# A change to a kernel

A Trainium2 kernel in raw Bass. Each change is traced through the code before it is run; then its result is given, and at the end why.

## The inputs

From the reference program:

~~~python
kernel_name = 'mk_gnn_resnorm_d4_gnn_r16_92e58b'
~~~

The reference program's inputs, by name, type and shape:

~~~text
x: float32 [12500, 64]
src: int32 [400000]
dst: int32 [400000]
edge_type_2: int32 [400000]
edge_weight: float32 [400000]
edge_weight_n2: float32 [400000]
L0_gnn_relation_emb: float32 [2, 64]
L0_gnn_att_w: float32 [128, 1]
L0_gnn_att_b: float32 [1]
L0_gnn_W_w: float32 [64, 64]
L0_gnn_W_b: float32 [64]
L1_gnn_W: float32 [64, 64]
L1_gnn_b: float32 [64]
~~~

## The kernel

This version passes the check below. Parts that the changes do not touch are left out, as marked.

~~~python
import concourse.bass as bass
from concourse import mybir
from concourse.alu_op_type import AluOpType as ALU
from contextlib import ExitStack
F32, I32, I16, BF16 = mybir.dt.float32, mybir.dt.int32, mybir.dt.int16, mybir.dt.bfloat16
ACT = mybir.ActivationFunctionType
AX = mybir.AxisListType
ds = bass.ds
P = 128
N, F, E = 12500, 64, 400000
C = E // P
GC = 5
NG = C // GC
Q = 125
CQ = C // Q
HQ = CQ // GC
GE = GC * P
T = (N + P - 1) // P
NP = T * P
LAST = N - (T - 1) * P
BT_ = 7
NB = T // BT_
BN = BT_ * P
KEYS = 2 * NP
ROWS = KEYS + P
EPS = 1e-5
NTAB = 3
XW = F + 1
CD = 1350
NT = (C - CD) // GC
G0 = CD // GC
D = 5
DT = D * T
WD = 64
WC = 96
FAR = 65536.0
NOWHERE = 1048576.0
R = 6
OHR = 3
BR = 10
PSD = 3
FZ = 4
C0 = 1000
G00 = C0 // GC
NT0 = NG - G00
MSGS = 2
IDXS = 4
UZ = 5
PARTS = [(0, 200, (5,), 4), (200, 300, (3, 2), 4), (300, 500, (2, 2, 1), 4), (500, 700, (1, 1, 1, 1, 1), 3),
         (700, 1050, (1, 1, 1, 1, 1), 4), (1050, CD, (1, 1, 1, 1, 1), D)]
BLOCKS = [(g + sum(parts[:i]), k) for a, b, parts, _ in PARTS for g in range(a, b, GC) for i, k in enumerate(parts)]
NBLK = len(BLOCKS)
BLOCK_OF = [b for b, (_, k) in enumerate(BLOCKS) for _ in range(k)]
def rows_of(c):
    return next((d for _, b, _, d in PARTS if c < b), WD)
ROWS_OF = [rows_of(c) for c, _ in BLOCKS]
NB0 = BLOCK_OF[C0 - 1] + 1
def segments(blocks_n, width):
    first, base = [], None
    for b in range(blocks_n):
        at = N * (BLOCKS[b][0] / C) ** 2
        if base is None or at - base > width - D - 6:
            first.append(b)
            base = at
    return first + [blocks_n], [s for s, (a, z) in enumerate(zip(first, first[1:] + [blocks_n])) for _ in range(a, z)]
SEGS, SEG_OF = segments(NBLK, WC)
NSEG = len(SEGS) - 1
SEGS0, SEG_OF0 = segments(NB0, WD)
NS0 = len(SEGS0) - 1
def slots(seg_of, block_cost, zone_cost, zones_per, slots_n, first):
    blocks_n, segs_n = len(seg_of), seg_of[-1] + 1
    per = (sum(block_cost) + segs_n * zones_per * zone_cost) / (slots_n - 6 - first)
    blocks, zones = [0], [0]
    b = z = 0
    spent = 0.0
    for n in range(slots_n):
        due = per * (n + 1 - first)
        while spent < due and z < segs_n * zones_per and b and z < zones_per * (seg_of[b - 1] + 1) and \
                (b == blocks_n or seg_of[b] != seg_of[b - 1]) and b == blocks[-1]:
            z += 1
            spent += zone_cost
        while spent < due and b < blocks_n and (b == 0 or seg_of[b] == seg_of[b - 1] or
                                                (z == zones_per * seg_of[b] and b == blocks[-1])):
            b += 1
            spent += block_cost[b - 1]
        blocks.append(b)
        zones.append(z)
    assert b == blocks_n and z == segs_n * zones_per
    return blocks, zones
BLOCK_END, ZONE_END = slots(SEG_OF, [max(0.17 * k * d, 0.1 * k * d + 0.16 * d) for (_, k), d in zip(BLOCKS, ROWS_OF)],
                            25.0 / FZ, FZ, NT, 0)
NU = -(-T // 4)
BLOCK0_END, ZONE0_END = slots(SEG_OF0, [0.13 * k * d + 0.24 * d for (_, k), d in zip(BLOCKS[:NB0], ROWS_OF)],
                              11.0, NU // UZ, NT0, 8)
def gathered(l, n):
    per_layer = (NT - n % R + R - 1) // R
    return (l * per_layer + n // R + 1) * 16 * GC
def padded(n):
    return -(-n // 8) * 8
ND, ND0, NTT = padded(NBLK), padded(NB0), padded(NT)
NCB = CD - C0
XB_AT = [min(n for n in range(NT0) if BLOCK0_END[n + 1] > SEGS0[s_]) for s_ in range(NS0)]
def landed(n):
    return [16 * (1 + len(range(k, n, NTAB))) for k in range(NTAB)]
def xw_loads(n):
    return 16 * sum(GC if G00 + m < G0 else 1 for m in range(n % 2, n + 1, 2))
SLICES = [(0, 32), (32, 64), (64, 84), (84, T)]
ZONES = [(0, 25), (25, 50), (50, 74), (74, T)]
def program(nc, x, src, dst, edge_type_2, edge_weight, edge_weight_n2, rel, att_w, att_b, W0, b0, W1, b1, out):
    ctx = ExitStack()
    with ctx:
        def sb(name, shape, dt=F32):
            return ctx.enter_context(nc.sbuf_tensor(name, shape, dt))
        def sem(name):
            return ctx.enter_context(nc.semaphore(name))
        tables = [nc.dram_tensor(f"table{k}", (ROWS, F), F32, kind="Internal").ap() for k in range(NTAB)]
        xt = [nc.dram_tensor(f"xt{l}", (NP, F), F32, kind="Internal").ap() for l in range(3)]
        key_rows = nc.dram_tensor("key_rows", (NG, GE), I16, kind="Internal").ap()
        cmin_d = nc.dram_tensor("cmin_d", (1, C), I32, kind="Internal").ap()
        base_d = nc.dram_tensor("base_d", (1, C), F32, kind="Internal").ap()
        bad_d = nc.dram_tensor("bad_d", (E,), F32, kind="Internal").ap()
        nbad_d = nc.dram_tensor("nbad_d", (1, 4 * NG), I32, kind="Internal").ap()
        nq_d = nc.dram_tensor("nq_d", (1, Q), F32, kind="Internal").ap()
        w_d = nc.dram_tensor("w_d", (2, P, C), F32, kind="Internal").ap()
        src_i = sb("src_i", [P, C], I32)
        dst_l = sb("dst_l", [P, C])
        big = sb("big", [P, 2 * CQ * P + 2 * C])
        y = big[:, 0:2 * CQ * P]
        w1_c, w12_c = (big[:, 2 * CQ * P + k * C:2 * CQ * P + (k + 1) * C] for k in range(2))
        dinfo = sb("dinfo", [1, ND + ND0 + NTT + 32 + 32 + padded(NCB)], I16)
        xs = sb("xs", [P, T * XW])
        acc = sb("acc", [P, NP])
        arena = sb("arena", [P, 11700])
        key_f = arena[:, 0:C]
        same = arena[:, 3125:3765].bitcast(BF16)
        oh = arena[:, 3765:4085].bitcast(BF16)
# ... lines 137 to 149 left out
        GW = GC * XW
        gbuf = arena[:, 0:R * GW]
        OW = GC * WD
# ... lines 153 to 172 left out
        zero_c = sb("zero_c", [P, 1])
# ... lines 174 to 210 left out
        segb0, boff0 = (arena[0:1, rows0 + k * ND0:rows0 + k * ND0 + NB0] for k in range(2))
        gmin = arena[0:1, rows0 + 2 * ND0:rows0 + 2 * ND0 + NT]
        rows1 = rows0 + 2 * ND0 + NTT
        sbase, sbase0 = arena[0:1, rows1:rows1 + NSEG], arena[0:1, rows1 + 32:rows1 + 32 + NS0]
        nq_row = stat[0:1, 0:Q]
        offs_i, offs0_i, cols_i, bases_i, bases0_i, cbase_i = (
            dinfo[:, sum(m[:k]):sum(m[:k + 1])] for m in [(ND, ND0, NTT, 32, 32, padded(NCB))] for k in range(6))
        si = y[:, 0:CD].bitcast(I32)
        badr = r_src
        kd = dst_l[:, 0:CD]
        nslo = src_i[:, 0:CD].bitcast(F32)
        nkt = key_f[:, 0:C0]
        dense = big[:, 0:WC * T]
        w_l = w12_c
        win = big[:, 0:2 * WD * T]
        stage = [big[:, 2 * CQ * P + p * NTAB * BN:2 * CQ * P + (p + 1) * NTAB * BN] for p in range(2)]
        ps = ctx.enter_context(nc.psum_tensor("ps", [P, 4096], F32))
        BK = 512
        ps_bt = ps[0:WD, 0:GE]
        ps_m = ps[:, 2 * BK:2 * BK + GC * F]
        ps_pair = [ps[:, (3 + 2 * p) * BK:(5 + 2 * p) * BK] for p in range(2)]
        ps_tr0 = [ps[:, (3 + p) * BK:(4 + p) * BK] for p in range(2)]
        ps_s = [ps[:, (5 + p) * BK:(6 + p) * BK] for p in range(2)]
        ps_d = [ps[:, k * BK:k * BK + DT] for k in range(PSD)]
        ps_w = [ps[:, (3 + p) * BK:(3 + p) * BK + WD] for p in range(2)]
        ps_f = ps[:, 5 * BK:5 * BK + WC]
        ps_x = ps[:, 6 * BK:6 * BK + P]
        iota_p = ps[:, 7 * BK:7 * BK + DT]
        ps_T = ps[0:F, 0:BN]
        ps_B = [ps[:, (2 + p) * BK:(2 + p) * BK + BT_ * F] for p in range(2)]
# ... lines 241 to 271 left out
        flush_done, cleared, f_add = ([sem(f"{n}{l}") for l in range(3)] for n in ("flush_done", "cleared", "f_add"))
# ... lines 273 to 275 left out
        lo_step = sem("lo_step")
# ... lines 277 to 284 left out
        block = ctx.enter_context(nc.Block())
        def wait_alone(eng, sem_, value):
            eng.wait_ge(sem_, value)
            if not isinstance(value, int):
                eng.sem_inc(passed, 1)
        class Row:
            def __init__(self, eng, nm, row, most):
                self.eng, self.row, self.most = eng, row, most
                self.r = [eng.alloc_register(f"{nm}{k}") for k in range(8)]
            def value(self, i):
                if i % 8 == 0:
                    self.eng.load(self.r, self.row[:, i:i + 8])
                return self.eng.snap(self.r[i % 8], min_val=0, max_val=self.most)
        class Fix:
            def __init__(self, eng, nm):
                self.eng = eng
                self.r = [eng.alloc_register(f"{nm}{k}") for k in range(4)]
                self.n = eng.alloc_register(f"{nm}_n")
            def total(self):
                self.eng.load(self.r, tot_i[0:1, 0:4])
                return self.eng.snap(self.r[0], min_val=0, max_val=E)
            def group(self, g):
                self.eng.load(self.r, badg[:, ds(g * 4, 4)])
                return self.eng.snap(self.r[0], min_val=0, max_val=GE)
            def next(self):
                self.eng.reg_add(self.n, self.n, 1)
                return self.eng.snap(self.n, min_val=1, max_val=3 * C)
        x3 = xs[:, :].rearrange("p (j f) -> p j f", f=XW)
        def bc(ap, n, m):
            return ap.unsqueeze(2).to_broadcast([ap.shape[0], n, m])
        def columns(a):
            return a.rearrange("p (q t) -> p t q", t=CQ)
# ... lines 317 to 319 left out
        def ps_tr(b):
            return ps[:, (b % 4) * BK:(b % 4) * BK + 4 * Q].rearrange("p (t q) -> p t q", q=Q)
        def evacuated(b):
            return [(b + 1) // 2, b // 2]
        def evacuate(eng, copy, which, b0, b1):
            for b in range(b0, b1):
                if b % 2 == which:
                    a, t, n = batches[b]
                    eng.wait_ge(tr_done, b + 1)
                    copy(columns(lists[a][1][:, :])[:, t:t + n, :], ps_tr(b)[:, 0:n, :]).then_inc(ev[which], 1)
# ... lines 330 to 332 left out
            def rows(a):
                return a.rearrange("(q e) -> q e", q=Q)
# ... lines 335 to 547 left out
        def _(act):
# ... lines 549 to 557 left out
            def codes(i):
                if i >= BR // GC:
                    act.wait_ge(blk0_sum, BLOCK_OF[(i - BR // GC) * GC + GC - 1] + 1)
                r = i * GC % BR
                for k in range(GC):
                    ins = act.activation(lo0[:, (r + k) * 2 * P:(r + k + 1) * 2 * P], iota2[:, :], ACT.Abs,
                                         bias=nkt[:, i * GC + k:i * GC + k + 1])
                ins.then_inc(lo0_step, 1)
                act.wait_ge(lo0_step, i + 1)
                at = lo0[:, r * 2 * P:(r + GC) * 2 * P]
                act.activation(at, at, ACT.Relu, bias=1.0, scale=-1.0).then_inc(lo0_done, 1)
            def codes_up_to(i, added):
                while i < C0 // GC and (i < BR // GC or BLOCK_OF[(i - BR // GC) * GC + GC - 1] < added):
                    codes(i)
                    i += 1
                return i
            def turned(u):
                act.wait_ge(at_ps, u + 1)
                if u >= 2:
                    act.wait_ge(s_sum, u - 1)
                w = min(4, T - u % NU * 4) * P
                act.copy(at_sb[u % 2][:, 0:w], ps_tr0[u % 2][:, 0:w]).then_inc(at_done, 1)
            def zone_clear0(z):
                i = z % (NU // UZ) * UZ * 4
                at = win[:, i * P:min(i + UZ * 4, T) * P]
                act.copy(at, zero_c[:, :].to_broadcast([P, at.shape[1]])).then_inc(cleared0, 1)
            code = 0
            for n in range(NT0):
# ... lines 586 to 588 left out
                kw = rows_of((G00 + n) * GC)
                act.copy(bts[0:kw, :], ps_bt[0:kw, :]).then_inc(bts_done, 1)
                for z in range(ZONE0_END[n], ZONE0_END[n + 1]):
                    for u in range(z * UZ, (z + 1) * UZ):
# ... lines 593 to 604 left out
                o = n % MSGS * GC * F
                act.copy(msg[:, o:o + GC * F], ps_m).then_inc(msg_done, 1)
            for t in range(2):
                act.wait_ge(att_z, 1)
                act.activation(att[:, t * T:(t + 1) * T], zatt[:, :], ACT.Sigmoid,
                               bias=relc[:, t:t + 1]).then_inc(att_c, 1)
            for b in range(NB):
                act.wait_ge(zt_ps[0], b + 1)
                act.copy(zT[0], ps_T).then_inc(zt_sb[0], 1)
                act.wait_ge(hb_done, b + 1)
                act.activation(hb, hb, ACT.Tanh).then_inc(th_done, 1)
            def square(k, b):
                act.wait_ge(cen_done, k * NB + b + 1)
                if b >= 2:
                    act.wait_ge(var_done, k * NB + b - 1)
                act.activation(squares[k][b % 2], y[:, b * BT_ * F:(b + 1) * BT_ * F], ACT.Square).then_inc(sq_done, 1)
            def root(k):
                act.wait_ge(var_done, (k + 1) * NB)
                act.activation(stat[:, T:2 * T], stat[:, T:2 * T], ACT.Sqrt, bias=epsc[:, 0:1],
                               scale=1.0 / F).then_inc(sd_done, 1)
            for b in range(NB):
                square(0, b)
            root(0)
            def clear(s_, l):
                for z, (lo, hi) in enumerate(ZONES):
                    act.wait_ge(flush_done[l], s_ * FZ + z + 1)
                    act.copy(dense[:, lo * WC:hi * WC],
                             zero_c[:, :].to_broadcast([P, (hi - lo) * WC])).then_inc(cleared[l], 1)
            steps = 0
            for l in range(3):
                weight = [None, w_l, w_l][l]
                lo_l = los.bitcast(BF16) if l == 0 else los
                if l:
                    act.wait_ge(w_back, l * 16)
                cleared_s = 0
                for i in range(CD // GC):
                    while cleared_s < NSEG - 1 and i > -(-BLOCKS[SEGS[cleared_s + 1]][0] // GC):
                        clear(cleared_s, l)
                        cleared_s += 1
                    if i >= BR // GC:
                        act.wait_ge(blk_sum[l], BLOCK_OF[(i - BR // GC) * GC + GC - 1] + 1)
                    if i >= 1:
                        act.wait_ge(lo_done[l], i)
                    o = (i * GC % BR) * P
                    for k in range(GC):
                        ins = act.activation(lo_d[:, k * P:(k + 1) * P], iota_f[:, 0:P], ACT.Abs,
                                             bias=nslo[:, i * GC + k:i * GC + k + 1])
                    ins.then_inc(lo_step, 1)
                    steps += 1
                    act.wait_ge(lo_step, steps)
                    if weight is None:
                        act.activation(lo_l[:, o:o + GC * P], lo_d, ACT.Relu, bias=1.0,
                                       scale=-1.0).then_inc(lo_done[l], 1)
                        continue
                    act.activation(lo_d, lo_d, ACT.Relu, bias=1.0, scale=-1.0).then_inc(lo_step, 1)
                    steps += 1
                    act.wait_ge(lo_step, steps)
                    for k in range(GC):
                        ins = act.mul(lo_l[:, o + k * P:o + (k + 1) * P], lo_d[:, k * P:(k + 1) * P],
                                      weight[:, i * GC + k:i * GC + k + 1])
                    ins.then_inc(lo_done[l], 1)
                for s_ in range(cleared_s, NSEG):
                    clear(s_, l)
                for b in range(NB + 1):
                    if l == 0 and b < NB:
                        act.wait_ge(zt_ps[1], b + 1)
                        if b:
                            act.wait_ge(b_done[1], b)
                        act.copy(zT[1], ps_T).then_inc(zt_sb[1], 1)
                    if b:
                        square(l + 1, b - 1)
                root(l + 1)
        @block.tensor
        def _(pe):
            pe.wait_ge(const_done, 4)
            for b, (a, t, n) in enumerate(batches):
# ... lines 681 to 686 left out
                for k in range(n):
                    last = pe.transpose(ps_tr(b)[:, k, :], lists[a][0][:, (t + k) * P:(t + k + 1) * P],
                                        ident[0:Q, 0:Q])
                last.then_inc(tr_done, 1)
            pe.wait_ge(ld_c, 7 * 16)
            for k in range(2):
                last = pe.transpose(ps_O[0][0:F, k * F:(k + 1) * F], w_in[:, k * F:(k + 1) * F], ident[0:F, 0:F])
            last.then_inc(wt_ps, 1)
            pe.wait_ge(ev[0], evacuated(len(batches))[0])
            pe.wait_ge(ev[1], evacuated(len(batches))[1])
            pe.wait_ge(wt_done, 2)
            def block_sums0(b):
# ... lines 699 to 707 left out
                for k in range(parts):
                    r = (c + k) % BR
                    for t in range(2):
                        q = (r * 2 + t) * P
                        last = pe.matmul(ps_pair[b % 2][:, t * BK:t * BK + w], lo0[:, q:q + P],
                                         blk0[:, r * DT:r * DT + w], start=(k == 0), stop=(k == parts - 1),
                                         skip_group_check=True)
                last.then_inc(blk0_sum, 1)
            def turn(u):
                s_, i = u // NU, u % NU
                if i == 0:
                    pe.wait_ge(d0_add, SEGS0[s_ + 1])
                if u >= 2:
                    pe.wait_ge(at_done, u - 1)
                for k in range(min(4, T - 4 * i)):
                    last = pe.transpose(ps_tr0[u % 2][:, k * P:(k + 1) * P], win_x[:, 4 * i + k, :], ident[:, :])
                last.then_inc(at_ps, 1)
            def key_sums(u):
                s_, i = u // NU, u % NU
                pe.wait_ge(at_done, u + 1)
                if i == 0:
                    pe.wait_ge(xb_in[s_ % 2], (s_ // 2 + 1) * 32)
                if u >= 2:
                    pe.wait_ge(s_add, u - 1)
                for k in range(min(4, T - 4 * i)):
                    last = pe.matmul(ps_s[u % 2][:, k * P:(k + 1) * P], at_sb[u % 2][:, k * P:(k + 1) * P], xb[s_ % 2],
                                     start=True, stop=True)
                last.then_inc(s_sum, 1)
# ... lines 736 to 763 left out
            with pe.If(fix.total() > 0):
                pe.wait_ge(f0_row, 16)
                pe.reg_mov(fix.n, 0)
                with pe.Fori(0, NG) as g:
                    with pe.If(fix.group(g) > 0):
                        with pe.Fori(0, GC):
                            wait_alone(pe, f0_same, fix.next())
                            pe.matmul(ps_x[:, 0:F], fsame, frow, start=True, stop=True).then_inc(f0_mm, 1)
                    pe.sem_inc(passed, 1)
            pe.sem_inc(passed, 1)
            pe.wait_ge(wt_done, 3)
            def zpath(l, b, wT, to):
                wait_alone(pe, z_done[l], b + 1)
                for k in range(BT_):
                    last = pe.transpose(ps_T[:, k * P:(k + 1) * P], zb[:, k * F:(k + 1) * F], ident[:, :])
                last.then_inc(zt_ps[l], 1)
                pe.wait_ge(zt_sb[l], b + 1)
                for k in range(BT_):
                    last = pe.matmul(to[:, k * F:(k + 1) * F], zT[l][:, k * P:(k + 1) * P], wT,
                                     start=True, stop=True)
                last.then_inc(b_done[l], 1)
            for b in range(NB):
                zpath(0, b, w0T[:, :], ps_B[0])
            pe.reg_mov(fix.n, 0)
            def fixup(l, M):
                with pe.If(fix.total() > 0):
# ... lines 790 to 792 left out
                    with pe.Fori(0, NG) as g:
                        with pe.If(fix.group(g) > 0):
                            with pe.Fori(0, GC):
                                n = fix.next()
                                with pe.Fori(0, T) as j:
                                    wait_alone(pe, fix_one, pe.snap(n * T + j + 1, min_val=1, max_val=3 * C * T + T))
                                    pe.matmul(ps_x[0:M, :], gbuf[:, 0:M], fix_oh, start=True,
                                              stop=True).then_inc(fix_mm, 1)
                        pe.sem_inc(passed, 1)
                pe.sem_inc(passed, 1)
            for l in range(3):
                M = F + 1 if l == 0 else F
                lo_l = los.bitcast(BF16) if l == 0 else los
                blk_l = blk.bitcast(BF16) if l == 0 else blk
                def block_sums(b, l=l, lo_l=lo_l, blk_l=blk_l):
                    c, parts = BLOCKS[b]
                    pe.wait_ge(lo_done[l], c // GC + 1)
                    pe.wait_ge(blk_done[l], b + 1)
                    if b >= PSD:
                        pe.wait_ge(d_add[l], b - PSD + 1)
                    w = ROWS_OF[b] * T
                    for k in range(parts):
                        r = (c + k) % BR
                        last = pe.matmul(ps_d[b % PSD][:, 0:w], lo_l[:, r * P:(r + 1) * P], blk_l[:, r * DT:r * DT + w],
                                         start=(k == 0), stop=(k == parts - 1))
                    last.then_inc(blk_sum[l], 1)
                dv = dense.rearrange("p (s d) -> p s d", s=T)
                def flush_zone(zi, l=l, M=M, dv=dv):
                    s_, z = zi // FZ, zi % FZ
                    if z == 0:
                        pe.wait_ge(d_add[l], SEGS[s_ + 1])
                        if s_:
                            pe.wait_ge(f_add[l], s_)
                    for t in range(*ZONES[z]):
                        last = pe.matmul(ps_f[0:M, :], xs[:, t * XW:t * XW + M], dv[:, t, :], start=(t == 0),
                                         stop=(t == T - 1), skip_group_check=True)
                    last.then_inc(flush_done[l], 1)
                for n in range(NT):
                    for zi in range(ZONE_END[n], ZONE_END[n + 1]):
                        flush_zone(zi)
                    for b in range(BLOCK_END[n], BLOCK_END[n + 1]):
                        block_sums(b)
                    pe.wait_ge(gath[n % R], gathered(l, n))
                    pe.wait_ge(oh_done[l], n + 1)
                    if n >= 2:
                        pe.wait_ge(acc_add[l], n - 1)
                    for k in range(GC):
                        o = (n % R) * GW + k * XW
                        q = (n % OHR) * OW + k * WD
                        last = pe.matmul(ps_w[n % 2][0:M, :], gbuf[:, o:o + M], ohr[:, q:q + WD], start=(k == 0),
                                         stop=(k == GC - 1), skip_group_check=True)
                    last.then_inc(agg_done[l], 1)
                fixup(l, M)
                rhs = w1T[:, :] if l == 0 else ident[0:F, 0:F]
                pe.wait_ge(main_end[l], 1)
                def sums_out(b, l=l, M=M, rhs=rhs):
                    if b >= 2:
                        pe.wait_ge(o_used[l], b - 1)
                    for k in range(BT_):
                        t = b * BT_ + k
                        last = pe.matmul(ps_O[b % 2][:, k * M:(k + 1) * M], acc[0:M, t * P:(t + 1) * P], rhs,
                                         start=True, stop=True)
                    last.then_inc(o_done[l], 1)
                for b in range(NB + 1):
                    if b < NB:
                        sums_out(b)
                    if l == 0 and b:
# ... lines 860 to 863 left out
                        for k in range(BT_):
                            last = pe.transpose(ps_T[:, k * P:(k + 1) * P], own[c % 2][:, k * F:(k + 1) * F],
                                                ident[:, :])
                        last.then_inc(zt_ps[1], 1)
                        pe.wait_ge(zt_sb[1], c + 1)
                        if c >= 2:
                            pe.wait_ge(yl_done, c - 1)
                        for k in range(BT_):
                            last = pe.matmul(ps_B[c % 2][:, k * F:(k + 1) * F], zT[1][:, k * P:(k + 1) * P],
                                             w1T[0:F, 0:F], start=True, stop=True)
                        last.then_inc(b_done[1], 1)
        @block.vector
        def _(dve):
            v = dve
            links = [0]
            def link(ins):
                links[0] += 1
                ins.then_inc(dch, 1)
                v.wait_ge(dch, links[0])
# ... lines 883 to 891 left out
            def per_block(rows, c_view, each):
                b0 = 0
                for c0, c1, parts, _ in PARTS:
                    m = (c1 - c0) // GC
                    r3 = rows[:, b0:b0 + m * len(parts)].rearrange("o (g i) -> o g i", i=len(parts))
                    c3 = c_view[:, c0:c1].rearrange("o (g k) -> o g k", k=GC)
                    for i, k in enumerate(parts):
                        o = sum(parts[:i])
                        each(r3[:, :, i], c3[:, :, o:o + k], m, k)
                    b0 += m * len(parts)
            def least(row, cols, m, k):
                if k == 1:
                    v.tensor_copy(row, cols[:, :, 0])
                else:
                    v.tensor_reduce(row, cols, AX.X, ALU.min)
            def spread_row(row, cols, m, k):
                if k == 1:
                    v.tensor_copy(cols[:, :, 0], row)
                else:
                    v.tensor_copy(cols, bc(row, m, k))
            def spread_bases(row, to, bases, segs):
                for s_ in range(len(segs) - 1):
                    ins = v.tensor_copy(bases[:, s_:s_ + 1], row[:, segs[s_]:segs[s_] + 1])
                link(ins)
                link(v.tensor_scalar(bases, bases, float(N - (WC if segs is SEGS else WD)), None, ALU.min))
                for s_ in range(len(segs) - 1):
                    ins = v.tensor_copy(to[:, segs[s_]:segs[s_ + 1]],
                                        bases[:, s_:s_ + 1].to_broadcast([1, segs[s_ + 1] - segs[s_]]))
                link(ins)
# ... lines 921 to 1000 left out
            def row(ap, m):
                return ap.unsqueeze(1).to_broadcast([P, m, F])
            def dense_codes():
                link(v.tensor_copy(si[:, 0:C0], nkt))
                link(v.tensor_single_scalar(si[:, 0:C0], si[:, 0:C0], 2 * P - 1, ALU.bitwise_and))
                link(v.tensor_single_scalar(nkt, si[:, 0:C0], -1.0, ALU.mult))
                v.sem_inc(codes_done, 1)
            def dense_keys(lo, hi, room):
                rows = rows_of(lo)
                far, tmp = room[:, 0:hi - lo], room[:, hi - lo:2 * (hi - lo)].bitcast(I32)
                at = kd[:, lo:hi]
                link(v.tensor_single_scalar(far, at, 0.0, ALU.is_lt))
                link(v.scalar_tensor_tensor(far, at, float(rows), far, ALU.is_ge, ALU.max))
                link(v.scalar_tensor_tensor(at, far, NOWHERE, at, ALU.mult, ALU.add))
                link(v.tensor_single_scalar(tmp, src_i[:, lo:hi], P.bit_length() - 1, ALU.arith_shift_right))
                link(v.scalar_tensor_tensor(at, tmp, float(rows), at, ALU.mult, ALU.add))
                link(v.tensor_single_scalar(tmp, src_i[:, lo:hi], P - 1, ALU.bitwise_and))
                link(v.tensor_single_scalar(nslo[:, lo:hi], tmp, -1.0, ALU.mult))
            def dense_runs(lo, hi, most):
                cuts = sorted({lo, hi} | {c for _, c, _, _ in PARTS if lo < c < hi})
                return [(c, min(c + most, z)) for a, z in zip(cuts, cuts[1:]) for c in range(a, z, most)]
            def bad_marks():
                link(v.tensor_single_scalar(badr, r_dst, 0.0, ALU.is_lt))
                link(v.scalar_tensor_tensor(badr, r_dst, wlim[:, 0:1], badr, ALU.is_ge, ALU.max))
                v.sem_inc(bad_done, 1)
            def bad_counts():
                link(v.tensor_reduce(nb_q[:, :], badr.rearrange("q (h e) -> q h e", h=HQ), AX.X, ALU.add))
                v.tensor_reduce(nq[:, :], nb_q[:, :], AX.X, ALU.add)
                link(v.tensor_copy(nb_i[:, :].rearrange("q (h w) -> q h w", w=4)[:, :, 0], nb_q[:, :]))
                v.sem_inc(nb_done, 1)
            def bad_total():
                v.wait_ge(nq_l, 16)
                link(v.tensor_reduce(fdst[0:1, :], nq_row, AX.X, ALU.add))
                v.tensor_copy(tot_i[:, :], fdst[0:1, :].to_broadcast([1, 4])).then_inc(tot_done, 1)
            def scores():
                v.wait_ge(ld_c, 7 * 16)
                v.wait_ge(ld_x, 32)
                link(v.tensor_tensor(yv, xv, row(attw[:, 0:F], T), ALU.mult))
                v.tensor_reduce(zatt[:, :], yv, AX.X, ALU.add)
                link(v.tensor_tensor(relb[:, :].rearrange("p (t f) -> p t f", f=F),
                                     relb[:, :].rearrange("p (t f) -> p t f", f=F), row(attw[:, F:2 * F], 2), ALU.mult))
                link(v.tensor_reduce(relc[:, :], relb[:, :].rearrange("p (t f) -> p t f", f=F), AX.X, ALU.add))
                link(v.tensor_scalar(relc[:, :], relc[:, :], attb[:, 0:1], None, ALU.add))
                v.sem_inc(att_z, 1)
            def block_hots0(b):
                c, parts = BLOCKS[b]
                if c + parts > BR:
                    v.wait_ge(blk0_sum, BLOCK_OF[c + parts - 1 - BR] + 1)
                w = ROWS_OF[b] * T
                for k in range(parts):
                    r = (c + k) % BR
                    ins = v.tensor_scalar(blk0[:, r * DT:r * DT + w], iota_p[:, 0:w], kd[:, c + k:c + k + 1], None,
                                          ALU.is_equal)
                ins.then_inc(blk0_done, 1)
            def hots0_up_to(b, added):
                while b < NB0 and (BLOCKS[b][0] + BLOCKS[b][1] <= BR or
                                   BLOCK_OF[BLOCKS[b][0] + BLOCKS[b][1] - 1 - BR] < added):
                    block_hots0(b)
                    b += 1
                return b
            offs0 = Row(v, "dve_z", offs0_i, WD - D)
            win_t = win.rearrange("p (s t d) -> p t s d", s=T, t=2)
            def block_add0(b):
                s_ = SEG_OF0[b]
                if b == SEGS0[s_]:
                    v.wait_ge(cleared0, s_ * (NU // UZ))
                rows = ROWS_OF[b]
                at = win_t[:, :, :, ds(offs0.value(b), rows)]
                if b:
                    v.wait_ge(d0_add, b)
                v.wait_ge(blk0_sum, b + 1)
                new = ps_pair[b % 2].rearrange("p (t c) -> p t c", t=2)[:, :, 0:rows * T]
                v.tensor_tensor(at, at, new.rearrange("p t (s d) -> p t s d", s=T), ALU.add).then_inc(d0_add, 1)
# ... lines 1074 to 1174 left out
            def centre(k, b):
                t = slice(b * BT_, (b + 1) * BT_)
                link(v.tensor_reduce(mean[:, t], yv[:, t, :], AX.X, ALU.add))
                link(v.tensor_scalar(mean[:, t], mean[:, t], 1.0 / F, None, ALU.mult))
                v.tensor_tensor(yv[:, t, :], yv[:, t, :], bc(mean[:, t], BT_, F), ALU.subtract).then_inc(cen_done, 1)
            def spread(k, b):
                v.wait_ge(sq_done, k * NB + b + 1)
                v.tensor_reduce(var[:, b * BT_:(b + 1) * BT_], squares[k][b % 2].rearrange("p (j f) -> p j f", f=F),
                                AX.X, ALU.add).then_inc(var_done, 1)
            def scale(k):
                v.wait_ge(sd_done, k + 1)
                link(v.reciprocal(rstd, var))
                for lo, hi in SLICES:
                    v.tensor_tensor(xv[:, lo:hi, :], yv[:, lo:hi, :], bc(rstd[:, lo:hi], hi - lo, F),
                                    ALU.mult).then_inc(x_new, 1)
# ... lines 1190 to 1192 left out
                if b:
                    spread(0, b - 1)
            scale(0)
            dense_s = dense.rearrange("p (s d) -> p s d", s=T)
            offs = Row(v, "dve_o", offs_i, WC - D)
            cols = Row(v, "dve_c", cols_i, N - WD)
            bases = Row(v, "dve_s", bases_i, N - WC)
            v.reg_mov(fix.n, 0)
            def fixup(l, M, weight):
                with v.If(fix.total() > 0):
                    if l == 0:
# ... lines 1204 to 1233 left out
            for l in range(3):
                M = F + 1 if l == 0 else F
                weight = [None, w_l, w_l][l]
                blk_l = blk.bitcast(BF16) if l == 0 else blk
                v.wait_ge(x_new, (l + 1) * len(SLICES))
                if l == 0:
                    link(v.memset(gbuf.rearrange("p (k f) -> p k f", f=XW)[:, :, F:XW], 1.0))
                    link(v.memset(dense[:, T * F:], 0.0))
                else:
                    v.wait_ge(w_back, l * 16)
                link(v.memset(dense[:, 0:T * F], 0.0))
                def tail_oh(n):
                    q = (n % OHR) * OW
                    return ohr[:, q:q + OW].rearrange("p (k d) -> p k d", k=GC)
                def tail_hots(n, l=l, weight=weight):
                    if n >= OHR:
                        v.wait_ge(agg_done[l], n - OHR + 1)
                    c = CD + n * GC
                    v.tensor_tensor(tail_oh(n), iota_p[:, 0:WD].unsqueeze(1).to_broadcast([P, GC, WD]),
                                    bc(dst_l[:, c:c + GC], GC, WD),
                                    ALU.is_equal).then_inc(oh_done[l] if weight is None else oh_plain[l - 1], 1)
                def tail_weights(n, l=l, weight=weight):
                    if weight is None:
                        return
                    c = CD + n * GC
                    v.wait_ge(oh_plain[l - 1], n + 1)
                    v.tensor_tensor(tail_oh(n), tail_oh(n), bc(weight[:, c:c + GC], GC, WD),
                                    ALU.mult).then_inc(oh_done[l], 1)
                def block_hots(b, l=l, blk_l=blk_l):
                    c, parts = BLOCKS[b]
                    if c + parts > BR:
                        v.wait_ge(blk_sum[l], BLOCK_OF[c + parts - 1 - BR] + 1)
                    w = ROWS_OF[b] * T
                    for k in range(parts):
                        r = (c + k) % BR
                        ins = v.tensor_scalar(blk_l[:, r * DT:r * DT + w], iota_p[:, 0:w], kd[:, c + k:c + k + 1], None,
                                              ALU.is_equal)
                    ins.then_inc(blk_done[l], 1)
                def block_add(b, l=l):
                    s_ = SEG_OF[b]
                    if b == SEGS[s_] and s_:
                        v.wait_ge(cleared[l], s_ * FZ)
                    rows = ROWS_OF[b]
                    at = dense_s[:, :, ds(offs.value(b), rows)]
                    if b:
                        v.wait_ge(d_add[l], b)
                    v.wait_ge(blk_sum[l], b + 1)
                    new = ps_d[b % PSD][:, 0:rows * T].rearrange("p (s d) -> p s d", s=T)
                    v.tensor_tensor(at, at, new, ALU.add).then_inc(d_add[l], 1)
                def flush_add(s_, added, l=l, M=M):
                    at = acc[0:M, ds(bases.value(s_), WC)]
                    v.wait_ge(acc_add[l], added)
                    v.wait_ge(flush_done[l], (s_ + 1) * FZ)
                    v.tensor_tensor(at, at, ps_f[0:M, :], ALU.add).then_inc(f_add[l], 1)
                def tail_add(n, flushed, l=l, M=M):
                    at = acc[0:M, ds(cols.value(n), WD)]
                    if n:
                        v.wait_ge(acc_add[l], n)
                    if flushed:
                        v.wait_ge(f_add[l], flushed)
                    v.wait_ge(agg_done[l], n + 1)
                    v.tensor_tensor(at, at, ps_w[n % 2][0:M, :], ALU.add).then_inc(acc_add[l], 1)
                def hots_up_to(b, added):
                    while b < NBLK and (BLOCKS[b][0] + BLOCKS[b][1] <= BR or
                                        BLOCK_OF[BLOCKS[b][0] + BLOCKS[b][1] - 1 - BR] < added):
                        block_hots(b)
                        b += 1
                    return b
# ... lines 1302 to 1306 left out
                tail_weights(1)
                for n in range(NT):
                    if n:
                        tail_add(n - 1, ZONE_END[n] // FZ)
                    if n + 2 < NT:
                        tail_hots(n + 2)
                    hot = hots_up_to(hot, BLOCK_END[n])
                    if n + 2 < NT:
                        tail_weights(n + 2)
                    for s_ in range(ZONE_END[n] // FZ, ZONE_END[n + 1] // FZ):
                        flush_add(s_, n)
                    for b in range(BLOCK_END[n], BLOCK_END[n + 1]):
                        block_add(b)
                        hot = hots_up_to(hot, b + 1)
                tail_add(NT - 1, NSEG)
                v.wait_ge(acc_add[l], NT)
                v.sem_inc(fix_free, 1)
                fixup(l, M, weight)
                v.wait_ge(cleared[l], NSEG * FZ)
                v.drain()
                v.sem_inc(main_end[l], 1)
                def batch(a, b):
                    return a[:, b * BT_:(b + 1) * BT_, :]
# ... lines 1330 to 1357 left out
_INS = ["x", "src", "dst", "edge_type_2", "edge_weight", "edge_weight_n2", "L0_gnn_relation_emb", "L0_gnn_att_w",
        "L0_gnn_att_b", "L0_gnn_W_w", "L0_gnn_W_b", "L1_gnn_W", "L1_gnn_b"]
def kernel(**inputs):
# ... lines 1361 to 1366 left out
    for name in _INS:
        a = _np.ascontiguousarray(inputs[name])
        arrays[f"in_{name}_dram"] = a
        args.append(nc.dram_tensor(f"in_{name}_dram", a.shape, _mybir.dt.from_np(a.dtype), kind="ExternalInput").ap())
    args.append(nc.dram_tensor("out_0_dram", (N, F), F32, kind="ExternalOutput").ap())
# ... lines 1372 to 1375 left out
~~~

## The check

Each version is built for the chip and then run in the instruction-level simulator with its race detector on. The run must end, and the outputs must be finite and agree with the reference within bounds. A version can fail by a data race, a semaphore race, a deadlock, NaN or inf, wrong values, a read of memory that it has not written, or a refusal by the build. The simulator fills memory that was never written with NaN and refuses most reads of bytes that still belong to an earlier tile. The race detector takes semaphore waits and drains, with what follows from them, as order. Queue order serves between TensorE's matmuls and transposes, except in the row-tile case below; on another engine it does not order a compute instruction's write after an earlier compute instruction's read, whatever the distance. It also counts as data races, when nothing orders them, two engines on one PSUM bank and 32-partition quadrant, reads included; two matmuls from different row tiles of one tiling mode into one bank and quadrant; and two Pool instructions in which different Q7 cores both read or both write the same 16 partitions, the cores being counted from each operand's start partition. A wait on an engine's compute instruction covers its earlier compute instructions. Most reads of SBUF or PSUM bytes last written under another tensor's name are refused, padding included.

## Change 1, to the kernel above

~~~diff
--- before.py
+++ after.py
@@ -32,14 +32,14 @@
 D = 5
 DT = D * T
 WD = 64
-WC = 96
+WC = 58
 FAR = 65536.0
 NOWHERE = 1048576.0
 R = 6
 OHR = 3
 BR = 10
-PSD = 3
-FZ = 4
+PSD = 4
+FZ = 7
 C0 = 1000
 G00 = C0 // GC
 NT0 = NG - G00
@@ -55,17 +55,17 @@
     return next((d for _, b, _, d in PARTS if c < b), WD)
 ROWS_OF = [rows_of(c) for c, _ in BLOCKS]
 NB0 = BLOCK_OF[C0 - 1] + 1
-def segments(blocks_n, width):
+def segments(blocks_n, width, slack):
     first, base = [], None
     for b in range(blocks_n):
         at = N * (BLOCKS[b][0] / C) ** 2
-        if base is None or at - base > width - D - 6:
+        if base is None or at - base > width - D - slack:
             first.append(b)
             base = at
     return first + [blocks_n], [s for s, (a, z) in enumerate(zip(first, first[1:] + [blocks_n])) for _ in range(a, z)]
-SEGS, SEG_OF = segments(NBLK, WC)
+SEGS, SEG_OF = segments(NBLK, WC, 4)
 NSEG = len(SEGS) - 1
-SEGS0, SEG_OF0 = segments(NB0, WD)
+SEGS0, SEG_OF0 = segments(NB0, WD, 6)
 NS0 = len(SEGS0) - 1
 def slots(seg_of, block_cost, zone_cost, zones_per, slots_n, first):
     blocks_n, segs_n = len(seg_of), seg_of[-1] + 1
@@ -87,8 +87,31 @@
         zones.append(z)
     assert b == blocks_n and z == segs_n * zones_per
     return blocks, zones
-BLOCK_END, ZONE_END = slots(SEG_OF, [max(0.17 * k * d, 0.1 * k * d + 0.16 * d) for (_, k), d in zip(BLOCKS, ROWS_OF)],
-                            25.0 / FZ, FZ, NT, 0)
+def trailing_slots(block_cost, zone_cost):
+    work = []
+    for s_ in range(NSEG + 1):
+        blocks = list(range(SEGS[s_], SEGS[s_ + 1])) if s_ < NSEG else []
+        zones = [(max(len(blocks) // 5, 2) + z * len(blocks) * 3 // (5 * FZ), z) for z in range(FZ if s_ else 0)]
+        for i, b in enumerate(blocks):
+            work += [(zone_cost, False) for at, _ in zones if at == i] + [(block_cost[b], True)]
+        work += [(zone_cost, False) for at, _ in zones if at >= len(blocks)]
+    per = sum(cost for cost, _ in work) / (NT - 6)
+    blocks, zones = [0], [0]
+    i, spent = 0, 0.0
+    for n in range(NT):
+        b, z = blocks[-1], zones[-1]
+        while i < len(work) and spent < per * (n + 1):
+            cost, is_block = work[i]
+            spent, i, b, z = spent + cost, i + 1, b + is_block, z + (not is_block)
+        blocks.append(b)
+        zones.append(z)
+    assert blocks[-1] == NBLK and zones[-1] == NSEG * FZ
+    for s_ in range(2, NSEG):
+        freed = next(n for n in range(NT) if zones[n + 1] >= (s_ - 1) * FZ)
+        assert freed < next(n for n in range(NT) if blocks[n + 1] > SEGS[s_])
+    return blocks, zones
+BLOCK_END, ZONE_END = trailing_slots(
+    [max(0.17 * k * d, 0.12 * k * d + 0.14 * d + 0.2) for (_, k), d in zip(BLOCKS, ROWS_OF)], 1.7)
 NU = -(-T // 4)
 BLOCK0_END, ZONE0_END = slots(SEG_OF0, [0.13 * k * d + 0.24 * d for (_, k), d in zip(BLOCKS[:NB0], ROWS_OF)],
                               11.0, NU // UZ, NT0, 8)
@@ -105,7 +128,7 @@
 def xw_loads(n):
     return 16 * sum(GC if G00 + m < G0 else 1 for m in range(n % 2, n + 1, 2))
 SLICES = [(0, 32), (32, 64), (64, 84), (84, T)]
-ZONES = [(0, 25), (25, 50), (50, 74), (74, T)]
+ZONES = [(z * T // FZ, (z + 1) * T // FZ) for z in range(FZ)]
 def program(nc, x, src, dst, edge_type_2, edge_weight, edge_weight_n2, rel, att_w, att_b, W0, b0, W1, b1, out):
     ctx = ExitStack()
     with ctx:
@@ -124,13 +147,15 @@
         w_d = nc.dram_tensor("w_d", (2, P, C), F32, kind="Internal").ap()
         src_i = sb("src_i", [P, C], I32)
         dst_l = sb("dst_l", [P, C])
-        big = sb("big", [P, 2 * CQ * P + 2 * C])
+        AR = 11700
+        mem = sb("mem", [P, AR + 2 * CQ * P + 2 * C])
+        big = mem[:, AR:]
         y = big[:, 0:2 * CQ * P]
         w1_c, w12_c = (big[:, 2 * CQ * P + k * C:2 * CQ * P + (k + 1) * C] for k in range(2))
-        dinfo = sb("dinfo", [1, ND + ND0 + NTT + 32 + 32 + padded(NCB)], I16)
+        dinfo = sb("dinfo", [1, ND + ND0 + NTT + 64 + 32 + padded(NCB)], I16)
         xs = sb("xs", [P, T * XW])
         acc = sb("acc", [P, NP])
-        arena = sb("arena", [P, 11700])
+        arena = mem[:, 0:AR]
         key_f = arena[:, 0:C]
         same = arena[:, 3125:3765].bitcast(BF16)
         oh = arena[:, 3765:4085].bitcast(BF16)
@@ -211,16 +236,18 @@
         segb0, boff0 = (arena[0:1, rows0 + k * ND0:rows0 + k * ND0 + NB0] for k in range(2))
         gmin = arena[0:1, rows0 + 2 * ND0:rows0 + 2 * ND0 + NT]
         rows1 = rows0 + 2 * ND0 + NTT
-        sbase, sbase0 = arena[0:1, rows1:rows1 + NSEG], arena[0:1, rows1 + 32:rows1 + 32 + NS0]
+        sbase, sbase0 = arena[0:1, rows1:rows1 + NSEG], arena[0:1, rows1 + 64:rows1 + 64 + NS0]
         nq_row = stat[0:1, 0:Q]
         offs_i, offs0_i, cols_i, bases_i, bases0_i, cbase_i = (
-            dinfo[:, sum(m[:k]):sum(m[:k + 1])] for m in [(ND, ND0, NTT, 32, 32, padded(NCB))] for k in range(6))
+            dinfo[:, sum(m[:k]):sum(m[:k + 1])] for m in [(ND, ND0, NTT, 64, 32, padded(NCB))] for k in range(6))
         si = y[:, 0:CD].bitcast(I32)
         badr = r_src
         kd = dst_l[:, 0:CD]
         nslo = src_i[:, 0:CD].bitcast(F32)
         nkt = key_f[:, 0:C0]
-        dense = big[:, 0:WC * T]
+        DENSE_AT = 9730
+        dense = [mem[:, DENSE_AT + p * WC * T:DENSE_AT + (p + 1) * WC * T] for p in range(2)]
+        assert DENSE_AT + 2 * WC * T <= AR + 2 * CQ * P + C
         w_l = w12_c
         win = big[:, 0:2 * WD * T]
         stage = [big[:, 2 * CQ * P + p * NTAB * BN:2 * CQ * P + (p + 1) * NTAB * BN] for p in range(2)]
@@ -231,10 +258,10 @@
         ps_pair = [ps[:, (3 + 2 * p) * BK:(5 + 2 * p) * BK] for p in range(2)]
         ps_tr0 = [ps[:, (3 + p) * BK:(4 + p) * BK] for p in range(2)]
         ps_s = [ps[:, (5 + p) * BK:(6 + p) * BK] for p in range(2)]
-        ps_d = [ps[:, k * BK:k * BK + DT] for k in range(PSD)]
+        ps_d = [ps[:, k * BK:k * BK + DT] for k in (0, 1, 2, 6)]
         ps_w = [ps[:, (3 + p) * BK:(3 + p) * BK + WD] for p in range(2)]
-        ps_f = ps[:, 5 * BK:5 * BK + WC]
-        ps_x = ps[:, 6 * BK:6 * BK + P]
+        ps_f = [ps[:, 5 * BK + p * WD:5 * BK + p * WD + WC] for p in range(2)]
+        ps_x = ps[:, 5 * BK + 2 * P:5 * BK + 3 * P]
         iota_p = ps[:, 7 * BK:7 * BK + DT]
         ps_T = ps[0:F, 0:BN]
         ps_B = [ps[:, (2 + p) * BK:(2 + p) * BK + BT_ * F] for p in range(2)]
@@ -625,46 +652,48 @@
             for b in range(NB):
                 square(0, b)
             root(0)
-            def clear(s_, l):
-                for z, (lo, hi) in enumerate(ZONES):
-                    act.wait_ge(flush_done[l], s_ * FZ + z + 1)
-                    act.copy(dense[:, lo * WC:hi * WC],
-                             zero_c[:, :].to_broadcast([P, (hi - lo) * WC])).then_inc(cleared[l], 1)
-            steps = 0
+            def clear(zi, l):
+                lo, hi = ZONES[zi % FZ]
+                act.wait_ge(flush_done[l], zi + 1)
+                act.copy(dense[zi // FZ % 2][:, lo * WC:hi * WC],
+                         zero_c[:, :].to_broadcast([P, (hi - lo) * WC])).then_inc(cleared[l], 1)
             for l in range(3):
                 weight = [None, w_l, w_l][l]
                 lo_l = los.bitcast(BF16) if l == 0 else los
                 if l:
                     act.wait_ge(w_back, l * 16)
-                cleared_s = 0
-                for i in range(CD // GC):
-                    while cleared_s < NSEG - 1 and i > -(-BLOCKS[SEGS[cleared_s + 1]][0] // GC):
-                        clear(cleared_s, l)
-                        cleared_s += 1
+                def codes(i, l=l, weight=weight, lo_l=lo_l):
                     if i >= BR // GC:
                         act.wait_ge(blk_sum[l], BLOCK_OF[(i - BR // GC) * GC + GC - 1] + 1)
                     if i >= 1:
                         act.wait_ge(lo_done[l], i)
                     o = (i * GC % BR) * P
+                    at = CD // GC * (l if l < 2 else 1) + (2 * i if l else i)
+                    if l == 2:
+                        at += 2 * CD // GC
                     for k in range(GC):
                         ins = act.activation(lo_d[:, k * P:(k + 1) * P], iota_f[:, 0:P], ACT.Abs,
                                              bias=nslo[:, i * GC + k:i * GC + k + 1])
                     ins.then_inc(lo_step, 1)
-                    steps += 1
-                    act.wait_ge(lo_step, steps)
+                    act.wait_ge(lo_step, at + 1)
                     if weight is None:
                         act.activation(lo_l[:, o:o + GC * P], lo_d, ACT.Relu, bias=1.0,
                                        scale=-1.0).then_inc(lo_done[l], 1)
-                        continue
+                        return
                     act.activation(lo_d, lo_d, ACT.Relu, bias=1.0, scale=-1.0).then_inc(lo_step, 1)
-                    steps += 1
-                    act.wait_ge(lo_step, steps)
+                    act.wait_ge(lo_step, at + 2)
                     for k in range(GC):
                         ins = act.mul(lo_l[:, o + k * P:o + (k + 1) * P], lo_d[:, k * P:(k + 1) * P],
                                       weight[:, i * GC + k:i * GC + k + 1])
                     ins.then_inc(lo_done[l], 1)
-                for s_ in range(cleared_s, NSEG):
-                    clear(s_, l)
+                i = 0
+                for n in range(NT + 1):
+                    while i < CD // GC and (i < BR // GC or BLOCK_OF[(i - BR // GC) * GC + GC - 1] < BLOCK_END[n] or
+                                            n < NT and BLOCK_OF[i * GC] < BLOCK_END[n + 1]):
+                        codes(i)
+                        i += 1
+                    for zi in range(ZONE_END[n - 1] if n else 0, ZONE_END[n]):
+                        clear(zi, l)
                 for b in range(NB + 1):
                     if l == 0 and b < NB:
                         act.wait_ge(zt_ps[1], b + 1)
@@ -816,22 +845,22 @@
                         last = pe.matmul(ps_d[b % PSD][:, 0:w], lo_l[:, r * P:(r + 1) * P], blk_l[:, r * DT:r * DT + w],
                                          start=(k == 0), stop=(k == parts - 1))
                     last.then_inc(blk_sum[l], 1)
-                dv = dense.rearrange("p (s d) -> p s d", s=T)
-                def flush_zone(zi, l=l, M=M, dv=dv):
+                def flush_zone(zi, l=l, M=M):
                     s_, z = zi // FZ, zi % FZ
                     if z == 0:
                         pe.wait_ge(d_add[l], SEGS[s_ + 1])
-                        if s_:
-                            pe.wait_ge(f_add[l], s_)
+                        if s_ >= 2:
+                            pe.wait_ge(f_add[l], s_ - 1)
                     for t in range(*ZONES[z]):
-                        last = pe.matmul(ps_f[0:M, :], xs[:, t * XW:t * XW + M], dv[:, t, :], start=(t == 0),
+                        last = pe.matmul(ps_f[s_ % 2][0:M, :], xs[:, t * XW:t * XW + M],
+                                         dense[s_ % 2][:, t * WC:(t + 1) * WC], start=(t == 0),
                                          stop=(t == T - 1), skip_group_check=True)
                     last.then_inc(flush_done[l], 1)
                 for n in range(NT):
+                    for b in range(BLOCK_END[n], BLOCK_END[n + 1]):
+                        block_sums(b)
                     for zi in range(ZONE_END[n], ZONE_END[n + 1]):
                         flush_zone(zi)
-                    for b in range(BLOCK_END[n], BLOCK_END[n + 1]):
-                        block_sums(b)
                     pe.wait_ge(gath[n % R], gathered(l, n))
                     pe.wait_ge(oh_done[l], n + 1)
                     if n >= 2:
@@ -1193,7 +1222,7 @@
                 if b:
                     spread(0, b - 1)
             scale(0)
-            dense_s = dense.rearrange("p (s d) -> p s d", s=T)
+            dense_s = [d.rearrange("p (s d) -> p s d", s=T) for d in dense]
             offs = Row(v, "dve_o", offs_i, WC - D)
             cols = Row(v, "dve_c", cols_i, N - WD)
             bases = Row(v, "dve_s", bases_i, N - WC)
@@ -1238,10 +1267,11 @@
                 v.wait_ge(x_new, (l + 1) * len(SLICES))
                 if l == 0:
                     link(v.memset(gbuf.rearrange("p (k f) -> p k f", f=XW)[:, :, F:XW], 1.0))
-                    link(v.memset(dense[:, T * F:], 0.0))
+                    link(v.memset(mem[:, DENSE_AT:AR], 0.0))
+                    link(v.memset(mem[:, AR + T * F:DENSE_AT + 2 * WC * T], 0.0))
                 else:
                     v.wait_ge(w_back, l * 16)
-                link(v.memset(dense[:, 0:T * F], 0.0))
+                link(v.memset(y[:, 0:T * F], 0.0))
                 def tail_oh(n):
                     q = (n % OHR) * OW
                     return ohr[:, q:q + OW].rearrange("p (k d) -> p k d", k=GC)
@@ -1271,10 +1301,10 @@
                     ins.then_inc(blk_done[l], 1)
                 def block_add(b, l=l):
                     s_ = SEG_OF[b]
-                    if b == SEGS[s_] and s_:
-                        v.wait_ge(cleared[l], s_ * FZ)
+                    if b == SEGS[s_] and s_ >= 2:
+                        v.wait_ge(cleared[l], (s_ - 1) * FZ)
                     rows = ROWS_OF[b]
-                    at = dense_s[:, :, ds(offs.value(b), rows)]
+                    at = dense_s[s_ % 2][:, :, ds(offs.value(b), rows)]
                     if b:
                         v.wait_ge(d_add[l], b)
                     v.wait_ge(blk_sum[l], b + 1)
@@ -1284,7 +1314,7 @@
                     at = acc[0:M, ds(bases.value(s_), WC)]
                     v.wait_ge(acc_add[l], added)
                     v.wait_ge(flush_done[l], (s_ + 1) * FZ)
-                    v.tensor_tensor(at, at, ps_f[0:M, :], ALU.add).then_inc(f_add[l], 1)
+                    v.tensor_tensor(at, at, ps_f[s_ % 2][0:M, :], ALU.add).then_inc(f_add[l], 1)
                 def tail_add(n, flushed, l=l, M=M):
                     at = acc[0:M, ds(cols.value(n), WD)]
                     if n:
@@ -1307,17 +1337,20 @@
                 tail_weights(1)
                 for n in range(NT):
                     if n:
-                        tail_add(n - 1, ZONE_END[n] // FZ)
+                        tail_add(n - 1, ZONE_END[n - 1] // FZ)
                     if n + 2 < NT:
                         tail_hots(n + 2)
                     hot = hots_up_to(hot, BLOCK_END[n])
                     if n + 2 < NT:
                         tail_weights(n + 2)
-                    for s_ in range(ZONE_END[n] // FZ, ZONE_END[n + 1] // FZ):
-                        flush_add(s_, n)
+                    if n:
+                        for s_ in range(ZONE_END[n - 1] // FZ, ZONE_END[n] // FZ):
+                            flush_add(s_, n)
                     for b in range(BLOCK_END[n], BLOCK_END[n + 1]):
                         block_add(b)
                         hot = hots_up_to(hot, b + 1)
+                for s_ in range(ZONE_END[NT - 1] // FZ, NSEG):
+                    flush_add(s_, NT - 1)
                 tail_add(NT - 1, NSEG)
                 v.wait_ge(acc_add[l], NT)
                 v.sem_inc(fix_free, 1)
~~~

### Trace

1. The diff, hunk by hunk.
- Constants: WC 96→58, PSD 3→4, FZ 4→7.
- `segments` gains a slack: 4 for SEGS, 6 for SEGS0.
- `trailing_slots` replaces `slots` for BLOCK_END/ZONE_END; ZONES come from a formula.
- `mem` [P, 24350] joins arena (0..11700) and big (the rest). The `dinfo` bases area goes 32→64, and sbase0 moves.
- `dense` becomes two buffers from 9730.
- PSUM: ps_d on banks 0, 1, 2, 6; two ps_f in bank 5; ps_x in bank 5 at 256.
- ACT: `clear` per zone, codes driven by slots, lo_step values by formula.
- PE: block_sums before zones; the f_add wait becomes s_-1; parity buffers.
- DVE: memsets, the `cleared` wait, flush_add one slot later, and a trailing flush_add.

2. Space. One dense buffer is 58·98 = 5684 columns, so two end at 9730+11368 = 21098. The assert limit is 11700+6400+3125 = 21225, which is also where w_l starts, so no overlap. Tensor names: arena and big are both `mem`, so crossing 11700 stays under one name.

3. Zeroing. For l=0 the memsets cover 9730..11700, 17972..21098 and y[0:6272] = 11700..17972: complete. For later layers only y is redone, and the rest relies on `clear`. Whether anything between layers writes arena 9730..11700 lies in left-out lines (137-172). The visible sizes gbuf 1950, ohr 960, los 1280, blk 4900 and lo_d 640 add to exactly 9730, which suits the choice. Not decided further.

4. lo_step. At l=0, at = i, last wait 270. At l=1, at = 270+2i, first wait 271, last 270+538+2 = 810. At l=2, at = 270+2i+540, first wait 811. Consecutive, so the values agree.

5. Segments. `at` = 0.00128·c², and a new one opens when c² grows by more than 49/0.00128 = 38281.25. The starts by hand are 0, 200, 280, 342, 395, 442, 484, 523, 559, 593, 625, … 1284, 1299, 1314, 1329, 1344. The next would need c > 1358, beyond 1350. That gives NSEG = 47, under 64. The last segment, s=46, holds only the six blocks c=1344..1349.

6. Slot cost. Blocks: 40·3.4 + 20·3.92 + 40·4.68 + 200·0.98 + 350·1.24 + 300·1.5 = 1481.6. Zones: 47·7·1.7 = 559.3. Total 2040.9, and per = 2040.9/349 ≈ 5.848.

7. Bank 5. Both ps_f halves lie in one bank, at columns 0..57 and 64..121, on the same partitions. The Trainium skill's PSUM page says a collision goes by bank and quadrant, not address, and includes a TensorE write against a VectorE read at disjoint columns. So does anything order PE's flush of segment s against `flush_add(s-1)`, which reads the other half? The removed wait was `pe.wait_ge(f_add[l], s_)`. Its replacement, `if s_ >= 2: pe.wait_ge(f_add[l], s_ - 1)`, covers the adds of segments 0..s-2 only.

8. A substitute order: zone 0 waits `d_add[l] >= SEGS[s_ + 1]`, the last block_add of segment s. If flush_add(s-1) precedes that block_add in DVE's queue, the wait covers it. DVE runs flush_add(s-1) one slot after the slot holding its last zone, before that slot's block_adds. So the last block of s must sit at least one slot after the last zone of s-1.

9. A middle trip: 15 blocks, zones at 3, 4, 5, 6, 8, 9, 10. From the last zone to block 14 the spent cost advances 1.7+4·1.5 = 7.7, more than 5.848. A later slot, so order holds. At d=4 with 24 blocks the last zone is before block 16: 1.7+7·1.24 = 10.4, again later. These segments close through the d_add wait.

10. The last trip with blocks, s=46 with 6 blocks. `max(len(blocks) // 5, 2)` = 2, and z·18//35 gives 0,0,1,1,2,2,3, so the zones of segment 45 stand at 2,2,3,3,4,4,5. The list ends: block 4, zone 6 of 45, block 5, then seven zones of 46. Measured back from the total (slot 349.0), zone 6 of 45 starts 15.1 earlier: 349−2.58 = 346.42. Block 5 starts 13.4 earlier: 346.71. Both are in slot 346. Zone 0 of 46 is at 346.97, slot 346; zones 1, 2, 3 are at 347.26, 347.55, 347.84, slot 347; zones 4, 5, 6 are in slot 348.

11. DVE side. The last block_add (b=1049) is in iteration 346. Iteration 347 does tail_add(346), then hots where any remain (tail_hots(349), tail_weights), then flush_add(45): `range(ZONE_END[346] // FZ, ZONE_END[347] // FZ)` with `ZONE_END[n - 1]` = ZONE_END[346] = 45·7 + zone 6 … needs care about the index shift; see the next step.

12. Index correction: ZONE_END[n+1] is the count after slot n. After slot 346 it is 46·7+1 = 323, so ZONE_END[347] = 323 and ZONE_END[346] ≤ 321. At n=347 the range is 45..46, so flush_add(45) does run in iteration 347, after the d_add that PE waited on.

13. PE side. Slot 346: block_sums, zone 6 of 45, zone 0 of 46 (waits d_add 1050 and f_add 45, i.e. adds 0..44), then tail matmul 346. DVE's tail_add(346) waits `agg_done` 347, so zone 0 is ordered before flush_add(45). Slot 347: no block_sums remain, and zones 1, 2, 3 of segment 46 have z≠0 and so carry no wait. PE's latest knowledge of DVE is `acc_add >= 345` (tail_add(344)), oh_done 347 and d_add 1050, all earlier than flush_add(45). flush_add(45) waits `acc_add` 347 and `flush_done` 322, met at zone 6 of 45, and nothing about zones 1..3 of 46. So PE writes ps_f[0] in bank 5 while DVE reads ps_f[1] in bank 5, partitions 0..64, with no order in either direction.

14. Remaining places. ps_d on bank 6 has no neighbour now that ps_x has left. ps_x in bank 5 is used in fixup, after the trailing flush_adds via fix_free (partly left out). The `cleared` wait (s_-1)·7 names the zones of s-2, and the build assert keeps those in earlier slots, so no cycle appears. tail_add waits for ZONE_END[n-1]//7 flushes, all issued in earlier DVE iterations.

15. Weighing: values and progress look sound, but the last short segment leaves an unordered PE write and DVE read of PSUM bank 5 in every layer, independent of timing. The race detector should report it first.

Verdict before the run: it fails with a data race (chance of passing: 6 in 100).

### Result

The version failed with a data race.

~~~text
PsumBankConflict: PSUM bank conflict (core 0): DVE READ(ps) and the earlier PE WRITE(ps) both use PSUM bank 5, partitions 0-31, and nothing orders them: the earlier instruction is PE instruction #18900 and engine DVE is only synchronized with PE instructions through #18884.
Prior Instruction I-83313 :  PE Matmult out=[dt.float32@ps_set+2560:[[4096, 65], [1, 58]]] in=[dt.float32@mem_set+11412:[[24350, 128], [1, 58]], dt.float32@xs_set+1885:[[6370, 128], [1, 65]]] start_tensor_calc=False stop_tensor_calc=False tile_size=(128, 128) tile_position=(0, 0) 
Current Instruction I-145898 : DVE TensorTensor out=[dt.float32@acc_set:R[DVE_tmp_145901][[12544, 65], [1, 58]]] in=[dt.float32@acc_set:R[DVE_tmp_145901][[12544, 65], [1, 58]], dt.float32@ps_set+2624:[[4096, 65], [1, 58]]] op=AluOpType.add  update:S[f_add0]++1
~~~

## Trying a fix

Step 13 found it: layer 0's `ps_f[0]` write at 2560 (t=29, zone 2 of segment 46) lies unordered beside `flush_add(45)` reading 2624. Restoring `f_add >= s_` would deadlock inside slot 346; the last block must instead follow in a later slot, as steps 8 and 9 need.

~~~diff
--- before.py
+++ after.py
@@ -103,4 +103,6 @@
         while i < len(work) and spent < per * (n + 1):
             cost, is_block = work[i]
+            if is_block and b + 1 in SEGS and zones[-1] < SEG_OF[b] * FZ:
+                break
             spent, i, b, z = spent + cost, i + 1, b + is_block, z + (not is_block)
         blocks.append(b)
~~~

Block 1049 moves to slot 347, so its `block_add` follows `flush_add(45)` and zone 0's wait for `d_add` 1050 covers that read. All zones of segment 45 precede the block in `work`, so the break cannot repeat forever. No circular wait appears. The main risk is a second fault, such as left-out code that dirties arena columns from 9730 on between layers. Chance of passing: 77 in 100.

The patched version passed the check.

The pass confirms that order was missing between the two halves of bank 5; the patched version was not run on a chip. The patch cures the fault: block 1049 waits one slot, and no buffer or wait changes. The new `break` keeps the last block of each segment in a later slot than the last zone of the segment before; the order rests on that placement together with zone 0's `d_add` wait, and no wait names the read in `flush_add` itself. "the last block must instead follow in a later slot" is too strong: holding zone 0 back to that slot, with `f_add >= s_`, would also order the pair.

## Why change 1 failed

The rule is the PSUM page's, cited in step 7: engines are kept apart by bank and quadrant, not by address. Before the change, `pe.wait_ge(f_add[l], s_)` made zone 0 of each later segment wait for the previous segment's add, whatever the slots. On a chip, a TensorE write overlapping the VectorE read in time raises `PSUM_COLLISION` and can corrupt the read.

The trace in hindsight. Steps 10 to 13 decided it, by the true cause. Recounted, their figures stand: 47 segments, 1050 blocks, 2040.9 of cost, 5.848 per slot, zone starts 346.42, 346.97 and 347.26, and 323 zones after slot 346. Step 11's unfinished `ZONE_END` reading is put right in step 12. The message itself names no segment; that it is 46 rests on this count.

Step 14 is false in "ps_d on bank 6 has no neighbour": `ps_s[1]` and the upper half of `ps_pair[1]` also lie in bank 6, for the earlier dense phase.

Step 3's "visible sizes" are extents read from the uses: only gbuf's definition is printed, and the indices give ohr 960, los 1280, blk 4900 and lo_d 640. Where these four lie in the arena is left out. Its open doubt about arena 9730..11700 is settled for the simulator, since the patched version keeps those buffers and passes. Step 14 on fixup also rested on left-out lines.

To carry over. When an accumulator is split into two halves of one PSUM bank and the wait on its reader is loosened by one, check every group, the shortest ones first, for a write that nothing orders against the other half's read, because collisions go by bank and quadrant.
